# Ternary weight quantisation split between GpSimd and VectorE, with the hidden-layer scale moved into the Relu activation

A Trainium2 kernel in raw Bass, reviewed for correctness before it was run.

## The reference

~~~python
import numpy as np
import jax
import jax.numpy as jnp
def _softmax(x, axis=-1):
    return jax.nn.softmax(x, axis=axis)
def _gelu(x):
    return jax.nn.gelu(x, approximate=True)
def _silu(x):
    return jax.nn.silu(x)
def _sigmoid(x):
    return jax.nn.sigmoid(x)
def _layernorm(x, axis=-1, eps=1e-05):
    m = jnp.mean(x, axis=axis, keepdims=True)
    v = jnp.var(x, axis=axis, keepdims=True)
    return (x - m) / jnp.sqrt(v + eps)
def _scatter_add(tgt, idx, src, axis=0):
    return tgt.at[idx].add(src)
def _segment_sum(src, seg, n):
    return jax.ops.segment_sum(src, seg, n)
kernel_name = 'mk_flamingo_gated_d1_seqx_r4_1924ad'
def setup_inputs(seed: int=0):
    np.random.seed(seed)
    _w = jnp.asarray
    def _rec_inputs():
        import jax
        import jax.numpy as jnp
        _rk = jax.random.key(seed)
        x = 7.22e-05 + 1 * jax.random.normal(jax.random.fold_in(_rk, 1), (32, 128, 256), jnp.float32)
        _lenS = 128 - jax.random.randint(jax.random.fold_in(_rk, 7), (32,), 0, max(1, 128 // 4) + 1, jnp.int32)
        _lenS2 = 128 - jax.random.randint(jax.random.fold_in(_rk, 8), (32,), 0, max(1, 128 // 4) + 1, jnp.int32)
        _ctx_1024P = jax.random.normal(jax.random.fold_in(_rk, 11), (32, 16, 256), jnp.float32)
        _ctx_1024c = jax.random.dirichlet(jax.random.fold_in(_rk, 511), 0.3 * jnp.ones((16,), jnp.float32), (32, 128))
        _ctx_1024t = jnp.einsum('bsk,bkd->bsd', _ctx_1024c, _ctx_1024P)
        _ctx_1024t = _ctx_1024t * jax.lax.rsqrt(jnp.mean(jnp.square(_ctx_1024t)) + 1e-12) * 0.953939
        ctx_1024 = 4.13588e-05 + 0.999923 * (_ctx_1024t + 0.3 * jax.random.normal(jax.random.fold_in(_rk, 611), (32, 128, 256), jnp.float32))
        _g = jax.random.normal(jax.random.fold_in(_rk, 9001), (2, 1), jnp.float32)
        _g = jnp.sign(_g) * jnp.maximum(jnp.abs(_g), 1.0) + (_g == 0) * 1.0
        g_xattn = _g[0]
        g_ffn = _g[1]
        return (x, ctx_1024, g_xattn, g_ffn)
    x, ctx_1024, g_xattn, g_ffn = _rec_inputs()
    def _L0_xattn_setup():
        import jax, jax.numpy as jnp
        import numpy as np
        from jax import lax
        NUM_HEADS = 16
        DIM = 256
        BATCH = 4
        SEQ = 512
        key = jax.random.key(seed)
        ks = jax.random.split(key, 12)
        f32 = jnp.float32
        q = jax.random.normal(ks[0], (BATCH, SEQ, DIM), dtype=f32)
        k = jax.random.normal(ks[1], (BATCH, SEQ, DIM), dtype=f32)
        v = jax.random.normal(ks[2], (BATCH, SEQ, DIM), dtype=f32)
        lim = 1.0 / np.sqrt(DIM)
        Wi = jax.random.uniform(ks[3], (DIM, DIM), minval=-lim, maxval=lim, dtype=f32)
        bi = jax.random.uniform(ks[4], (DIM,), minval=-lim, maxval=lim, dtype=f32)
        Wg = jax.random.uniform(ks[5], (DIM, DIM), minval=-lim, maxval=lim, dtype=f32)
        bg = jax.random.uniform(ks[6], (DIM,), minval=-lim, maxval=lim, dtype=f32)
        Wo = jax.random.uniform(ks[7], (DIM, DIM), minval=-lim, maxval=lim, dtype=f32)
        bo = jax.random.uniform(ks[8], (DIM,), minval=-lim, maxval=lim, dtype=f32)
        A = jax.random.normal(ks[9], (DIM, DIM), dtype=f32) * 0.1
        Bm = jax.random.normal(ks[10], (DIM, DIM), dtype=f32) * 0.1
        decay = jnp.full((1, NUM_HEADS, 1), 0.9, dtype=f32)
        return dict(q=q, k=k, v=v, Wi=Wi, bi=bi, Wg=Wg, bg=bg, A=A, Bm=Bm, Wo=Wo, bo=bo, decay=decay)
    _L0_xattn_all = _L0_xattn_setup()
    _L0_xattn_in = {k: v for k, v in _L0_xattn_all.items() if k in ('Wi', 'bi', 'Wg', 'bg', 'A', 'Bm', 'Wo', 'bo', 'decay')}
    del _L0_xattn_all
    def _L0_ffn_setup():
        import jax, jax.numpy as jnp
        import numpy as np
        EPS = 1e-05
        def _quantize(W):
            gamma = jnp.mean(jnp.abs(W))
            return jnp.clip(jnp.round(W / (gamma + EPS)), -1.0, 1.0)
        key = jax.random.key(seed)
        k_x, k_w1, k_b1, k_w2, k_b2 = jax.random.split(key, 5)
        n_embd = 256
        d_ff = 4 * n_embd
        B, S = (4, 1024)
        bound1 = 1.0 / np.sqrt(n_embd)
        bound2 = 1.0 / np.sqrt(d_ff)
        x = jax.random.normal(k_x, (B, S, n_embd), dtype=jnp.float32)
        W1 = jax.random.uniform(k_w1, (d_ff, n_embd), jnp.float32, -bound1, bound1)
        b1 = jax.random.uniform(k_b1, (d_ff,), jnp.float32, -bound1, bound1)
        W2 = jax.random.uniform(k_w2, (n_embd, d_ff), jnp.float32, -bound2, bound2)
        b2 = jax.random.uniform(k_b2, (n_embd,), jnp.float32, -bound2, bound2)
        return {'x': x, 'W1': W1, 'b1': b1, 'W2': W2, 'b2': b2}
    _L0_ffn_all = _L0_ffn_setup()
    _L0_ffn_in = {k: v for k, v in _L0_ffn_all.items() if k in ('W1', 'b1', 'W2', 'b2')}
    del _L0_ffn_all
    return {'x': x, 'ctx_1024': ctx_1024, 'g_xattn': g_xattn, 'g_ffn': g_ffn, 'L0_xattn_Wi': _L0_xattn_in['Wi'], 'L0_xattn_bi': _L0_xattn_in['bi'], 'L0_xattn_Wg': _L0_xattn_in['Wg'], 'L0_xattn_bg': _L0_xattn_in['bg'], 'L0_xattn_A': _L0_xattn_in['A'], 'L0_xattn_Bm': _L0_xattn_in['Bm'], 'L0_xattn_Wo': _L0_xattn_in['Wo'], 'L0_xattn_bo': _L0_xattn_in['bo'], 'L0_xattn_decay': _L0_xattn_in['decay'], 'L0_ffn_W1': _L0_ffn_in['W1'], 'L0_ffn_b1': _L0_ffn_in['b1'], 'L0_ffn_W2': _L0_ffn_in['W2'], 'L0_ffn_b2': _L0_ffn_in['b2']}
def reference(x, ctx_1024, g_xattn, g_ffn, L0_xattn_Wi, L0_xattn_bi, L0_xattn_Wg, L0_xattn_bg, L0_xattn_A, L0_xattn_Bm, L0_xattn_Wo, L0_xattn_bo, L0_xattn_decay, L0_ffn_W1, L0_ffn_b1, L0_ffn_W2, L0_ffn_b2):
    import jax
    import jax.numpy as jnp
    def _L0_xattn_ref(q, k, v, Wi, bi, Wg, bg, A, Bm, Wo, bo, decay):
        import jax, jax.numpy as jnp
        import numpy as np
        from jax import lax
        NUM_HEADS = 16
        DIM = 256
        BATCH = 4
        SEQ = 512
        B, S, D = q.shape
        H = decay.shape[1]
        hd = D // H
        qh = jnp.moveaxis(q.reshape(B, S, H, hd), 1, 0)
        kh = jnp.moveaxis(k.reshape(B, S, H, hd), 1, 0)
        vh = jnp.moveaxis(v.reshape(B, S, H, hd), 1, 0)
        def step(carry, xs):
            r, state = carry
            qt, kt, vt = xs
            r = decay * r + kt * vt
            retained = (qt * r).reshape(B, D)
            inp = retained @ Wi.T + bi
            gate = jax.nn.sigmoid(inp @ Wg.T + bg)
            blended = gate * state + (1.0 - gate) * inp
            state = jnp.tanh(blended @ A.T + inp @ Bm.T)
            out = state @ Wo.T + bo
            return ((r, state), out)
        r0 = jnp.zeros((B, H, hd), dtype=q.dtype)
        s0 = jnp.zeros((B, D), dtype=q.dtype)
        _, outs = lax.scan(step, (r0, s0), (qh, kh, vh))
        return jnp.moveaxis(outs, 0, 1)
    def _L0_ffn_ref(x, W1, b1, W2, b2):
        import jax, jax.numpy as jnp
        import numpy as np
        EPS = 1e-05
        def _quantize(W):
            gamma = jnp.mean(jnp.abs(W))
            return jnp.clip(jnp.round(W / (gamma + EPS)), -1.0, 1.0)
        Wq1 = _quantize(W1)
        Wq2 = _quantize(W2)
        h = jax.nn.relu(jnp.einsum('bsd,fd->bsf', x, Wq1) + b1)
        out = jnp.einsum('bsf,df->bsd', h, Wq2) + b2
        return out
    x = x + jnp.tanh(g_xattn[0]) * _L0_xattn_ref(_layernorm(x, axis=-1), ctx_1024, ctx_1024, L0_xattn_Wi, L0_xattn_bi, L0_xattn_Wg, L0_xattn_bg, L0_xattn_A, L0_xattn_Bm, L0_xattn_Wo, L0_xattn_bo, L0_xattn_decay)
    x = x + jnp.tanh(g_ffn[0]) * _L0_ffn_ref(_layernorm(x, axis=-1), L0_ffn_W1, L0_ffn_b1, L0_ffn_W2, L0_ffn_b2)
    return x
_drawn_inputs = setup_inputs
def setup_inputs(seed=0):
    import zlib
    import numpy as np
    out = dict(_drawn_inputs(seed))
    spreads = {'L0_xattn_decay': (0.8999999761581421, 0.2)}
    factors = {'L0_xattn_bi': 24.025, 'L0_xattn_bg': 37.443, 'L0_ffn_b1': 22.521, 'L0_ffn_b2': 64.0}
    for name, (base, spread) in spreads.items():
        noise = np.random.default_rng([zlib.crc32(name.encode()), seed]).standard_normal(out[name].shape)
        drawn = base * np.exp(spread * noise) if base else spread * noise
        out[name] = jnp.asarray(drawn.astype(out[name].dtype))
    for name, factor in factors.items():
        out[name] = (out[name] * factor).astype(out[name].dtype)
    return out
~~~

## The kernel before

This version passed the check below.

Parts that the change does not touch are left out, as marked.

~~~python
import concourse.bass as bass
from concourse import mybir
from contextlib import ExitStack
def build(nc, x_in, ctx_in, wsq_in, w1_in, w2_in, cols_in, rows_in, out):
    f32 = mybir.dt.float32
    f32r = mybir.dt.float32r
    f16 = mybir.dt.float16
    bf16 = mybir.dt.bfloat16
    i32 = mybir.dt.int32
    ALU = mybir.AluOpType
    ACT = mybir.ActivationFunctionType
    AX = mybir.AxisListType
    P = 128
    NC, _, TILES, D = x_in.shape
    K = D // P
    B = ctx_in.shape[3]
    T = ctx_in.shape[4]
    N = B * T
    F = w1_in.shape[2] // P
    PAIRS = F // 2
    LN_EPS, Q_EPS = 1e-5, 1e-5
    STATE_SCALE = 2.0 ** 4
    OUT_SCALE = 2.0 ** 12
    NORM_SCALE = 2.0 ** 10
    WEIGHT_TOP = 2.0 ** 8
    HIDDEN_TOP = 2.0 ** 13
    HIDDEN_BOUND = float(D)
    assert K == 2 and T * B * K <= 512 and TILES * P == N and F % 2 == 0 and NC % 2 == 0
    C_BI, C_BG, C_DECAY, C_B1 = 0, K, 2 * K, 3 * K
    C_GX, C_GF = 3 * K + F, 3 * K + F + 1
    NCOLS = 3 * K + F + 2
    WI, WG, BM, WA, WO = range(5)
    ctx = ExitStack()
    with ctx:
        def sb(name, shape, dt=f32):
            return ctx.enter_context(nc.sbuf_tensor(name, shape, dt))
        def sem(name):
            return ctx.enter_context(nc.semaphore(name))
        wsq = [sb(f"wsq{n}", [P, K, D]) for n in range(5)]
        wi_hi, wi_lo = sb("wi_hi", [P, K, D], f32r), sb("wi_lo", [P, K, D], f32r)
        wg_hi, wg_lo = sb("wg_hi", [P, K, D], f32r), sb("wg_lo", [P, K, D], f32r)
        bm_hi, bm_lo = sb("bm_hi", [P, K, D], f32r), sb("bm_lo", [P, K, D], f32r)
        aw_hi, aw_lo = sb("aw_hi", [P, K, D], f32r), sb("aw_lo", [P, K, D], f32r)
        wo_scaled = sb("wo_scaled", [P, K, D])
        a_hi, a_lo = sb("a_hi", [P, K, D], f16), sb("a_lo", [P, K, D], f16)
        wo_hi, wo_lo = sb("wo_hi", [P, K, D], f16), sb("wo_lo", [P, K, D], f16)
        w1_raw, w2_raw = sb("w1_raw", [P, K, F * P]), sb("w2_raw", [P, F, D])
        w1_q, w2_q = sb("w1_q", [P, K, F * P], bf16), sb("w2_q", [P, F, D], bf16)
        below = sb("below", [P, F * D // 4])
        w_abs, unused = sb("w_abs", [P, 4, F * D // 2]), sb("unused", [P, 1])
        cols = sb("cols", [P, NCOLS])
        rows = sb("rows", [P, 2, D])
        bo_g, b2_g = sb("bo_g", [P, D]), sb("b2_g", [P, D])
        b1_s = sb("b1_s", [P, F])
        ident = sb("ident", [P, P])
        ones = sb("ones", [P, P])
        idle = sb("idle", [P, D], bf16)
        minus_half, eps = sb("minus_half", [P, TILES]), sb("eps", [P, TILES])
        mx = sb("mx", [P, 3])
        mx_t = sb("mx_t", [3, 1])
        mx_d = sb("mx_d", [3, 3])
        top = sb("top", [P, 3])
        pow2 = sb("pow2", [P, 3])
        inv = sb("inv", [P, 3])
        sc = sb("sc", [P, 8])
        S_A, S_CH, I_CH, S_WO, S_W1, S_H = (sc[:, n:n + 1] for n in range(6))
        gates = sb("gates", [P, 2])
        gate_sc = sb("gate_sc", [P, 2])
        gsum = sb("gsum", [P, 4])
        gpart = sb("gpart", [P, 2])
        thr = sb("thr", [P, 2])
        thr_n = sb("thr_n", [P, 2])
        x_norm = sb("x_norm", [P, 2, TILES, D])
        x_res = sb("x_res", [P, 2, TILES, D])
        cx = sb("cx", [P, 2, K, B, T])
        cx2 = sb("cx2", [P, K, B, T])
        keep = sb("keep", [P, K, B, T])
        r = sb("r", [P, K, B, T])
# ... lines 79 to 103 left out
        def bank(name):
            return ctx.enter_context(nc.psum_tensor(name, [P, 512], f32))
# ... lines 106 to 139 left out
        def plus(q, d):
            return (q[0], q[1] + d)
        def upto(q, per=1, k=None):
            return number(q) * per + (per if k is None else k)
        def landed(q):
            return q[0] * 16 + (q[1] // 2 + 1) * 16
        def exists(q):
            return not isinstance(q[0], int) or 0 <= q[1] < NC
        HEAD, TAIL = 4, 4
        BODIES = NC + 2
        TURNS = (BODIES - HEAD - TAIL) // 2
        def run(eng, body):
            for n in range(HEAD):
                body((0, n))
            with eng.Fori(0, TURNS) as i:
                for u in range(2):
                    body((i, HEAD + u))
            for n in range(BODIES - TAIL, BODIES):
                body((0, n))
        def stages(c):
            if not isinstance(c[0], int):
                return plus(c, 2), plus(c, 1), c, plus(c, -1), plus(c, -2)
            return tuple(plus(c, d) if exists(plus(c, d)) else None for d in (2, 1, 0, -1, -2))
        TERNARY_AT = {(0, 4): (0,), (0, 5): (1,), (0, 6): (2,), (0, 7): (3,), (1, 0): (4,), (1, 2): (5,),
                      (1, 4): (6,), (1, 6): (7,)}
        HIDDEN_SLOTS = (0, 1, 2, 4)
        def quarter(w, n):
            size = F * D // QUARTERS
            return w[:, :, :].rearrange("p k n -> p (k n)")[:, n * size:(n + 1) * size]
        def step_cols(j):
            return slice(j * B, (j + 1) * B)
        QUARTERS = 4
        PREP = ["zero", "keep", "mx", "mx_t", "mx_d", "bound", "top", "inv", "s_a", "sc", "a_lo", "bm_lo", "aw_lo", "gates_out",
                "gpart", "gmean", "thr", "thr_n"]
        PREP += [f"{step}{n}" for n in range(2 * QUARTERS) for step in ("below", "sign")]
        done = {name: n + 1 for n, name in enumerate(PREP)}
        PPREP = ["wi", "wg", "wo_scaled", "wo"]
        pdone = {name: n + 1 for n, name in enumerate(PPREP)}
        APREP = ["gates", "wi", "wg", "a", "bm", "aw", "sums", "wo"]
        APREP += [f"w1_q{n}" for n in range(QUARTERS)]
        adone = {name: n + 1 for n, name in enumerate(APREP)}
        block = ctx.enter_context(nc.Block())
        @block.sync
        def _(sp):
            def load_norm(q):
                if exists(plus(q, -2)):
                    sp.wait_ge(xh1_set, upto(plus(q, -2)))
                    sp.wait_ge(squared, upto(plus(q, -2)))
                sp.dma_start(x_norm[:, q[1] % 2, :, :], x_in[number(q)]).then_inc(x_norm_in[q[1] % 2], 16)
                sp.dma_start(cx[:, q[1] % 2, :, :, :], ctx_in[number(q)]).then_inc(cx_in[q[1] % 2], 16)
            load_norm((0, 0))
            for n in (WA, WG, BM):
                sp.dma_start(wsq[n][:, :, :], wsq_in[n]).then_inc(wsq_in_s[n], 16)
            load_norm((0, 1))
            sp.dma_start(rows[:, :, :], rows_in).then_inc(rows_in_s, 16)
            sp.dma_start(w1_raw[:, :, :], w1_in).then_inc(w1_in_s, 16)
            sp.dma_start(w2_raw[:, :, :], w2_in).then_inc(w2_in_s, 16)
            def store(q):
                sp.wait_ge(y_set, upto(q))
# ... lines 199 to 214 left out
        def _(pool):
            nc.gpsimd.memset(idle[:, :], 0.0).then_inc(idle_set, 1)
            nc.gpsimd.memset(ident[:, :], 0.0).then_inc(const_set, 1)
            nc.gpsimd.memset(ones[:, :], 1.0).then_inc(const_set, 1)
            nc.gpsimd.memset(minus_half[:, :], -0.5)
            nc.gpsimd.memset(eps[:, :], LN_EPS).then_inc(const_set, 1)
            nc.gpsimd.memset(state[:, 1, :, N - B:N], 0.0).then_inc(const_set, 1)
            pool.wait_ge(const_set, 4)
            nc.gpsimd.affine_select(out=ident[:, :], in_=ident[:, :], compare_op=ALU.not_equal, fill=1.0,
                                    base=0, pattern=[[-1, P]], channel_multiplier=1).then_inc(const_set, 1)
            def rstd1_of(q):
                pool.wait_ge(mean1, upto(q))
                nc.gpsimd.tensor_tensor(ve1[:, :], mv1[:, :, 1], eps[:, :], ALU.add).then_inc(vare1, 1)
                pool.wait_ge(vare1, upto(q))
                if exists(plus(q, -1)):
                    pool.wait_ge(xh1_set, upto(plus(q, -1)))
                nc.gpsimd.tensor_tensor(rs1[:, :], ve1[:, :], minus_half[:, :], ALU.pow).then_inc(rstd1, 1)
            def low(name, whole, high, part):
                pool.wait_ge(act_prep, adone[name])
                high = high[:, :, :] if high.dtype == f16 else high[:, :, :].bitcast(f32)
                nc.gpsimd.tensor_tensor(part[:, :, :], whole[:, :, :], high, ALU.subtract).then_inc(pool_prep, 1)
            rstd1_of((0, 0))
            low("wi", wsq[WI], wi_hi, wi_lo)
            low("wg", wsq[WG], wg_hi, wg_lo)
            rstd1_of((0, 1))
            pool.wait_ge(dve_prep, done["sc"])
            nc.gpsimd.tensor_scalar(wo_scaled[:, :, :], wsq[WO][:, :, :], S_WO, None, ALU.mult).then_inc(pool_prep, 1)
            pool.wait_ge(pool_prep, pdone["wo_scaled"])
            low("wo", wo_scaled, wo_hi, wo_lo)
            def body(c):
                norm, project, chain, attend, ffn = stages(c)
                if attend:
                    pool.wait_ge(x_res_in[attend[1] % 2], landed(attend))
                    if isinstance(c[0], int) and c[1] == 1:
                        pool.wait_ge(dve_prep, done["gates_out"])
                    if exists(plus(attend, -1)):
                        pool.wait_ge(x1_set, upto(plus(attend, -1)))
                    nc.gpsimd.tensor_tensor(x_bo[:, :, :], x_res[:, attend[1] % 2, :, :],
                                            bo_g[:, :].unsqueeze(1).to_broadcast([P, TILES, D]), ALU.add).then_inc(x_bo_set, 1)
                if norm:
                    rstd1_of(norm)
                if attend:
                    pool.wait_ge(mean2, upto(attend))
                    nc.gpsimd.tensor_tensor(ve2[:, :], mv2[:, :, 1], eps[:, :], ALU.add).then_inc(vare2, 1)
                    pool.wait_ge(vare2, upto(attend))
                    nc.gpsimd.tensor_tensor(rs2[:, :], ve2[:, :], minus_half[:, :], ALU.pow).then_inc(rstd2, 1)
                    if exists(plus(attend, -2)):
                        pool.wait_ge(y_set, upto(plus(attend, -2)))
                    nc.gpsimd.tensor_tensor(x1_b2[:, attend[1] % 2, :, :], x1[:, :, :],
                                            b2_g[:, :].unsqueeze(1).to_broadcast([P, TILES, D]), ALU.add).then_inc(x1_b2_set, 1)
            run(pool, body)
        @block.scalar
        def _(act):
            act.dma_start(wsq[WI][:, :, :], wsq_in[WI]).then_inc(wsq_in_s[WI], 16)
            act.dma_start(cols[:, :], cols_in).then_inc(cols_in_s, 16)
            act.dma_start(wsq[WO][:, :, :], wsq_in[WO]).then_inc(wsq_in_s[WO], 16)
            act.wait_ge(const_set, 4)
            nc.scalar.activation(unused[:, :], ones[:, 0:1], ACT.Sigmoid)
            act.wait_ge(cols_in_s, 16)
            nc.scalar.activation(gates[:, :], cols[:, C_GX:C_GX + 2], ACT.Tanh).then_inc(act_prep, 1)
            def square(q):
                act.wait_ge(cx_in[q[1] % 2], landed(q))
                if exists(plus(q, -1)):
                    act.wait_ge(r_set, upto(plus(q, -1)))
                nc.scalar.activation(cx2[:, :, :, :], cx[:, q[1] % 2, :, :, :], ACT.Square).then_inc(squared, 1)
            square((0, 0))
            act.wait_ge(wsq_in_s[WI], 16)
            nc.scalar.copy(wi_hi[:, :, :], wsq[WI][:, :, :]).then_inc(act_prep, 1)
            act.wait_ge(wsq_in_s[WG], 16)
            nc.scalar.copy(wg_hi[:, :, :], wsq[WG][:, :, :]).then_inc(act_prep, 1)
            def ret_high(q):
                act.wait_ge(ret_set, upto(q))
                nc.scalar.copy(ret_hi[:, :, :], ret[:, :, :]).then_inc(ret_hi_set, 1)
            def inp_out(q):
                act.wait_ge(inp_sum, upto(q))
                for m in range(K):
                    last = nc.scalar.activation(inp[:, m, :], inp_ps[:, m * N:(m + 1) * N], ACT.Identity,
                                                bias=cols[:, C_BI + m:C_BI + m + 1])
                last.then_inc(inp_set, 1)
                act.wait_ge(inp_set, upto(q))
                nc.scalar.copy(inp_hi[:, :, :], inp[:, :, :]).then_inc(inp_hi_set, 1)
            def gate_out(q):
                act.wait_ge(gate_sum, upto(q))
                for m in range(K):
                    last = nc.scalar.activation(gate[:, q[1] % 2, m, :], ret_ps[:, m * N:(m + 1) * N], ACT.Sigmoid,
                                                bias=cols[:, C_BG + m:C_BG + m + 1])
                last.then_inc(gate_set, 1)
            def rest_high(q):
                act.wait_ge(rest_set, upto(q))
                nc.scalar.copy(rest_hi[:, :, :], rest[:, :, :]).then_inc(rest_hi_set, 1)
            def state_high(q):
                act.wait_ge(state_set, upto(q, T))
                nc.scalar.mul(s_hi[:, :, :], state[:, q[1] % 2, :, :], OUT_SCALE).then_inc(s_hi_set, 1)
            def normed_high(q):
                act.wait_ge(xh2_t, upto(q))
                nc.scalar.mul(xt_hi[:, q[1] % 2, :, :], att_ps[:, :].rearrange("p (k n) -> p k n", k=K), NORM_SCALE).then_inc(xt_hi_set, 1)
            def hidden(q, p):
                act.wait_ge(hid_sum, upto(q, PAIRS, p + 1))
                if p >= 2:
                    act.wait_ge(h_lo_set, upto(q, PAIRS, p - 1))
                elif exists(plus(q, -1)):
                    act.wait_ge(h_lo_set, upto(plus(q, -1), PAIRS, PAIRS + p - 1))
                for u in range(2):
                    last = nc.scalar.activation(hid[:, p % 2, u, :], hid_ps[p % 2][:, u * N:(u + 1) * N], ACT.Relu,
                                                bias=b1_s[:, 2 * p + u:2 * p + u + 1])
                last.then_inc(hid_set, 1)
            def hidden_high(q, p):
                act.wait_ge(hid_set, upto(q, PAIRS, p + 1))
                nc.scalar.copy(h_hi[:, 2 * p:2 * p + 2, :], hid[:, p % 2, :, :]).then_inc(h_hi_set, 1)
            def tanh_step(q, j):
                act.wait_ge(step_sum, upto(q, T, j + 1))
                nc.scalar.activation(state[:, q[1] % 2, :, step_cols(j)],
                                     pre_ps[q[1] % 2][:, :].rearrange("p (k n) -> p k n", k=K)[:, :, step_cols(j)],
                                     ACT.Tanh, scale=I_CH).then_inc(state_set, 1)
            def half_sum(n):
                w = (w1_raw[:, :, :].rearrange("p k n -> p (k n)") if n < 2 else
                     w2_raw[:, :, :].rearrange("p f n -> p (f n)"))
                act.wait_ge(w1_in_s if n < 2 else w2_in_s, 16)
                size = F * D // 2
                return nc.scalar.activation(w_abs[:, n, :], w[:, n % 2 * size:(n % 2 + 1) * size], ACT.Abs,
                                            accum_out=gsum[:, n:n + 1])
            def scaled_high(high, weight, by):
                act.wait_ge(wsq_in_s[weight], 16)
                nc.scalar.mul(high[:, :, :], wsq[weight][:, :, :], by).then_inc(act_prep, 1)
            ret_high((0, 0))
            square((0, 1))
            act.wait_ge(dve_prep, done["s_a"])
            scaled_high(a_hi, WA, S_A)
            inp_out((0, 0))
            act.wait_ge(dve_prep, done["sc"])
            scaled_high(bm_hi, BM, S_CH)
            scaled_high(aw_hi, WA, S_CH)
# ... lines 347 to 350 left out
            def body(c):
# ... lines 352 to 355 left out
                for j in range(T):
# ... lines 357 to 370 left out
                    if j == 6:
                        if project:
                            rest_high(project)
                        if attend:
                            normed_high(attend)
                    if peeled == 0:
                        if j == 0:
                            half_sum(2)
                        if j == 1:
                            half_sum(3).then_inc(act_prep, 1)
                        if j == 2:
                            scaled_high(wo_hi, WO, S_WO)
                    for n in TERNARY_AT.get((peeled, j), ()):
                        if n < QUARTERS:
                            act.wait_ge(dve_prep, done[f"sign{n}"])
                            nc.scalar.mul(quarter(w1_q, n), quarter(w1_raw, n), S_W1).then_inc(act_prep, 1)
            run(act, body)
        @block.vector
        def _(dve):
            def prep(name, ins):
                ins.then_inc(dve_prep, 1)
                dve.wait_ge(dve_prep, done[name])
            def norm_stats(q):
                dve.wait_ge(x_norm_in[q[1] % 2], landed(q))
                for t in range(TILES):
                    last = nc.vector.bn_stats(st1[:, t, :], x_norm[:, q[1] % 2, t, :])
                last.then_inc(stats1, 1)
                dve.wait_ge(stats1, upto(q))
# ... lines 399 to 410 left out
            def scan(q):
# ... lines 412 to 419 left out
                nc.vector.tensor_tensor_scan(r[:, :, :, :].rearrange("p k b t -> p (k b t)"),
                                             keep[:, :, :, :].rearrange("p k b t -> p (k b t)"),
                                             cx2[:, :, :, :].rearrange("p k b t -> p (k b t)"),
                                             0.0, ALU.mult, ALU.add).then_inc(r_set, 1)
            def retain(q):
                dve.wait_ge(xh1_t, upto(q))
                dve.wait_ge(r_set, upto(q))
                nc.vector.tensor_tensor(ret[:, :, :].rearrange("p k (t b) -> p k t b", t=T),
                                        ret_ps[:, :].rearrange("p (k t b) -> p k t b", k=K, t=T),
                                        r[:, :, :, :].rearrange("p k b t -> p k t b"), ALU.mult).then_inc(ret_set, 1)
            def ret_low(q):
                dve.wait_ge(ret_hi_set, upto(q))
# ... lines 432 to 446 left out
            def gated_state(q, j):
# ... lines 448 to 459 left out
                nc.vector.scalar_tensor_tensor(out=m_hi[:, :, :], in0=before, scalar=STATE_SCALE, in1=now,
                                               op0=ALU.mult, op1=ALU.mult).then_inc(m_hi_set, 1)
                nc.vector.scalar_tensor_tensor(out=m_all[:, :, :], in0=before, scalar=STATE_SCALE, in1=now,
                                               op0=ALU.mult, op1=ALU.mult).then_inc(m_all_set, 1)
                dve.wait_ge(m_all_set, upto(q, T, j + 1))
                nc.vector.tensor_tensor(m_lo[:, :, :], m_all[:, :, :], m_hi[:, :, :], ALU.subtract).then_inc(m_lo_set, 1)
            def state_low(q):
                dve.wait_ge(s_hi_set, upto(q))
                nc.vector.scalar_tensor_tensor(out=s_lo[:, :, :], in0=state[:, q[1] % 2, :, :], scalar=OUT_SCALE,
                                               in1=s_hi[:, :, :], op0=ALU.mult, op1=ALU.subtract).then_inc(s_lo_set, 1)
            def residual(q):
                dve.wait_ge(x_bo_set, upto(q))
# ... lines 472 to 474 left out
                nc.vector.scalar_tensor_tensor(out=x1[:, :, :], in0=att_ps[:, :].rearrange("p (t d) -> p t d", t=TILES),
                                               scalar=gate_sc[:, 0:1], in1=x_bo[:, :, :],
                                               op0=ALU.mult, op1=ALU.add).then_inc(x1_set, 1)
            def x1_stats(q):
                dve.wait_ge(x1_set, upto(q))
# ... lines 480 to 493 left out
            def normed_low(q):
                dve.wait_ge(xt_hi_set, upto(q))
                nc.vector.scalar_tensor_tensor(out=xt_lo[:, q[1] % 2, :, :], in0=att_ps[:, :].rearrange("p (k n) -> p k n", k=K),
                                               scalar=NORM_SCALE, in1=xt_hi[:, q[1] % 2, :, :],
                                               op0=ALU.mult, op1=ALU.subtract).then_inc(xt_lo_set, 1)
            def hidden_low(q, p):
                dve.wait_ge(h_hi_set, upto(q, PAIRS, p + 1))
                nc.vector.tensor_tensor(h_lo[:, 2 * p:2 * p + 2, :], hid[:, p % 2, :, :],
                                        h_hi[:, 2 * p:2 * p + 2, :], ALU.subtract).then_inc(h_lo_set, 1)
            def finish(q):
# ... lines 504 to 507 left out
                nc.vector.scalar_tensor_tensor(out=y[:, q[1] % 2, :, :], in0=y_ps[:, :].rearrange("p (t d) -> p t d", t=TILES),
                                               scalar=gate_sc[:, 1:2], in1=x1_b2[:, q[1] % 2, :, :],
                                               op0=ALU.mult, op1=ALU.add).then_inc(y_set, 1)
            def scaled_low(name, high, part, weight, by):
                dve.wait_ge(act_prep, adone[name])
                high = high[:, :, :] if high.dtype == f16 else high[:, :, :].bitcast(f32)
                prep(f"{name}_lo", nc.vector.scalar_tensor_tensor(out=part[:, :, :], in0=wsq[weight][:, :, :],
# ... lines 515 to 529 left out
            dve.wait_ge(wsq_in_s[WO], 16)
            prep("mx", nc.vector.tensor_reduce(mx[:, 1:2], wsq[WO][:, :, :], AX.XY, ALU.max, apply_absolute_value=True))
            retain((0, 0))
            dve.wait_ge(pe_prep, 1)
            prep("mx_t", nc.vector.tensor_reduce(mx_t[:, :], att_ps[0:3, 0:P], AX.X, ALU.max))
            prep("mx_d", nc.vector.tensor_scalar(mx_d[:, :], ident[0:3, 0:3], mx_t[:, :], None, ALU.mult))
            ret_low((0, 0))
            dve.wait_ge(pe_prep, 2)
            nc.vector.tensor_scalar(top[:, 0:2], y_ps[:, 0:2], 2.0 ** -60, None, ALU.max)
            prep("bound", nc.vector.tensor_scalar(top[:, 2:3], y_ps[:, 2:3], HIDDEN_BOUND, None, ALU.add))
            prep("top", nc.vector.tensor_scalar(pow2[:, :].bitcast(i32), top[:, :].bitcast(i32), 0x7F800000, None,
                                                ALU.bitwise_and))
            prep("inv", nc.vector.reciprocal(inv[:, :], pow2[:, :]))
            prep("s_a", nc.vector.tensor_scalar(S_A, inv[:, 0:1], WEIGHT_TOP, None, ALU.mult))
            nc.vector.tensor_scalar(S_CH, inv[:, 0:1], WEIGHT_TOP * STATE_SCALE, None, ALU.mult)
            nc.vector.tensor_scalar(I_CH, pow2[:, 0:1], 1.0 / (WEIGHT_TOP * STATE_SCALE), None, ALU.mult)
            nc.vector.tensor_scalar(S_WO, inv[:, 1:2], WEIGHT_TOP, None, ALU.mult)
            nc.vector.tensor_scalar(S_W1, inv[:, 2:3], HIDDEN_TOP / NORM_SCALE, None, ALU.mult)
            prep("sc", nc.vector.tensor_scalar(S_H, inv[:, 2:3], HIDDEN_TOP, None, ALU.mult))
            norm_stats((0, 1))
            norm_mean((0, 1))
            scaled_low("a", a_hi, a_lo, WA, S_A)
            inp_low((0, 0))
            scaled_low("bm", bm_hi, bm_lo, BM, S_CH)
            scaled_low("aw", aw_hi, aw_lo, WA, S_CH)
            dve.wait_ge(act_prep, adone["gates"])
            nc.vector.tensor_scalar(gate_sc[:, 0:1], pow2[:, 1:2], 1.0 / (WEIGHT_TOP * OUT_SCALE), gates[:, 0:1],
                                    ALU.mult, ALU.mult)
            nc.vector.tensor_scalar(gate_sc[:, 1:2], pow2[:, 2:3], 1.0 / HIDDEN_TOP, gates[:, 1:2], ALU.mult, ALU.mult)
            nc.vector.tensor_scalar(b1_s[:, :], cols[:, C_B1:C_B1 + F], S_H, None, ALU.mult)
            dve.wait_ge(rows_in_s, 16)
            nc.vector.tensor_scalar(b2_g[:, :], rows[:, 1, :], gates[:, 1:2], None, ALU.mult)
            prep("gates_out", nc.vector.tensor_scalar(bo_g[:, :], rows[:, 0, :], gates[:, 0:1], None, ALU.mult))
            norm_apply((0, 1))
            rest_all((0, 0))
            scan((0, 1))
            rest_low((0, 0))
            def sums_of_partition():
                dve.wait_ge(act_prep, adone["sums"])
                prep("gpart", nc.vector.tensor_reduce(gpart[:, :], gsum[:, :].rearrange("p (w h) -> p w h", w=2),
                                                                  AX.X, ALU.add))
            def threshold():
                dve.wait_ge(pe_prep, 3)
                prep("gmean", nc.vector.tensor_scalar(thr[:, :], y_ps[:, 0:2], 1.0 / (F * P * D), Q_EPS,
                                                      ALU.mult, ALU.add))
                prep("thr", nc.vector.tensor_scalar(thr[:, :], thr[:, :], 0.5, None, ALU.mult))
                prep("thr_n", nc.vector.tensor_scalar(thr_n[:, :], thr[:, :], -1.0, None, ALU.mult))
            def ternary(n):
                w, piece = n // QUARTERS, n % QUARTERS
                raw = quarter((w1_raw, w2_raw)[w], piece)
                prep(f"below{n}", nc.vector.tensor_scalar(below[:, :], raw, thr_n[:, w:w + 1], None, ALU.is_lt))
                prep(f"sign{n}", nc.vector.scalar_tensor_tensor(out=raw if w == 0 else quarter(w2_q, piece), in0=raw,
                                                                scalar=thr[:, w:w + 1], in1=below[:, :],
                                                                op0=ALU.is_gt, op1=ALU.subtract))
            def body(c):
                norm, project, chain, attend, ffn = stages(c)
                peeled = c[1] if isinstance(c[0], int) else None
                for j in range(T):
                    if chain:
                        gated_state(chain, j)
                    if j == 0:
                        if norm:
                            norm_stats(norm)
                        if attend:
                            state_low(attend)
# ... lines 595 to 646 left out
        def _(pe):
# ... lines 648 to 657 left out
            def normed_t(q):
                pe.wait_ge(xh1_set, upto(q))
                for t in range(TILES):
                    for k in range(K):
# ... lines 662 to 664 left out
            def inp_product(q):
                pe.wait_ge(ret_lo_set, upto(q))
                parts(lambda m: inp_ps[:, m * N:(m + 1) * N], wi_hi, wi_lo, ret_hi, ret_lo).then_inc(inp_sum, 1)
            def gate_product(q):
                pe.wait_ge(inp_lo_set, upto(q))
                parts(lambda m: ret_ps[:, m * N:(m + 1) * N], wg_hi, wg_lo, inp_hi, inp_lo).then_inc(gate_sum, 1)
            def from_inp(q, m):
                if m == 0 and exists(plus(q, -2)):
                    pe.wait_ge(state_set, upto(plus(q, -2), T))
                parts(lambda m: pre_ps[q[1] % 2][:, m * N:(m + 1) * N], bm_hi, bm_lo, inp_hi, inp_lo,
                      start=True, stop=False, blocks=(m,))
            def from_rest(q):
                pe.wait_ge(rest_lo_set, upto(q))
                parts(lambda m: pre_ps[q[1] % 2][:, m * N:(m + 1) * N], aw_hi, aw_lo, rest_hi, rest_lo,
                      start=False, stop=False)
            def step(q, j):
                pe.wait_ge(m_hi_set, upto(q, T, j + 1))
                for m in range(K):
                    for k in range(K):
                        for w in (a_hi, a_lo):
                            nc.tensor.matmul(pre_ps[q[1] % 2][:, m * N + j * B:m * N + (j + 1) * B],
                                             w[:, k, m * P:(m + 1) * P], m_hi[:, k, :],
                                             start=False, stop=False, skip_group_check=True)
                pe.wait_ge(m_lo_set, upto(q, T, j + 1))
                for m in range(K):
                    for k in range(K):
# ... lines 691 to 694 left out
            def output_product(q, t):
                if t == 0:
                    pe.wait_ge(s_lo_set, upto(q))
                cut = slice(t * P, (t + 1) * P)
                terms = [(s, w, k) for k in range(K) for s, w in ((s_hi, wo_hi), (s_hi, wo_lo), (s_lo, wo_hi))]
# ... lines 700 to 704 left out
            def x1_t(q):
                pe.wait_ge(xh2_set, upto(q))
                for t in range(TILES):
                    for k in range(K):
# ... lines 709 to 711 left out
            def hidden_product(q, p):
                if p == 0:
                    pe.wait_ge(xt_lo_set, upto(q))
                if p >= 2:
                    pe.wait_ge(hid_set, upto(q, PAIRS, p - 1))
                elif exists(plus(q, -1)):
                    pe.wait_ge(hid_set, upto(plus(q, -1), PAIRS, PAIRS + p - 1))
                par = q[1] % 2
                for u in range(2):
                    cut = slice((2 * p + u) * P, (2 * p + u + 1) * P)
                    terms = [(v, k) for k in range(K) for v in (xt_hi, xt_lo)]
                    for n, (v, k) in enumerate(terms):
                        last = nc.tensor.matmul(hid_ps[p % 2][:, u * N:(u + 1) * N], w1_q[:, k, cut], v[:, par, k, :],
                                                start=n == 0, stop=n == len(terms) - 1)
                last.then_inc(hid_sum, 1)
            def y_product(q, f):
                if f == 0 and exists(plus(q, -1)):
                    pe.wait_ge(y_set, upto(plus(q, -1)))
                pe.wait_ge(h_lo_set, upto(q, PAIRS, f // 2 + 1))
                for t in range(TILES):
                    for h in (h_hi, h_lo):
                        last = nc.tensor.matmul(y_ps[:, t * D:(t + 1) * D], h[:, f, t * P:(t + 1) * P], w2_q[:, f, :],
                                                start=f == 0 and t == 0 and h is h_hi,
                                                stop=f == F - 1 and h is h_lo, skip_group_check=True)
                if f == F - 1:
                    last.then_inc(y_sum, 1)
            def keep_warm(n):
                for _ in range(n):
                    nc.tensor.matmul(hid_ps[1][:, 0:D], idle[:, 0:P], idle[:, :], start=True, stop=True)
            WARM = {"start": 38, "mx": 6, "top": 4, "inp": 16, "bm": 8}
            WARM_STEP = (4, 4)
            pe.wait_ge(idle_set, 1)
            keep_warm(WARM["start"])
            pe.wait_ge(const_set, 5)
            normed_t((0, 0))
            pe.wait_ge(dve_prep, done["mx"])
            nc.tensor.transpose(att_ps[0:3, 0:P], mx[:, :], ident[:, :]).then_inc(pe_prep, 1)
            keep_warm(WARM["mx"])
            pe.wait_ge(dve_prep, done["mx_d"])
            nc.tensor.matmul(y_ps[:, 0:3], ones[0:3, :], mx_d[:, :], start=True, stop=True).then_inc(pe_prep, 1)
            keep_warm(WARM["top"])
            pe.wait_ge(pool_prep, pdone["wi"])
            inp_product((0, 0))
            keep_warm(WARM["inp"])
            pe.wait_ge(pool_prep, pdone["wg"])
            gate_product((0, 0))
            pe.wait_ge(dve_prep, done["bm_lo"])
            from_inp((0, 0), 0)
            from_inp((0, 0), 1)
            keep_warm(WARM["bm"])
            pe.wait_ge(dve_prep, done["aw_lo"])
            from_rest((0, 0))
            def body(c):
                norm, project, chain, attend, ffn = stages(c)
                peeled = c[1] if isinstance(c[0], int) else None
                for j in range(T):
                    if chain:
                        step(chain, j)
                    if ffn and j < PAIRS:
                        if peeled == 2 and j == 0:
                            pe.wait_ge(act_prep, adone[f"w1_q{QUARTERS - 1}"])
                        hidden_product(ffn, j)
                    if j == 0 and project:
                        normed_t(project)
                    if j < TILES and attend:
                        if peeled == 1 and j == 0:
                            pe.wait_ge(pool_prep, pdone["wo"])
                        output_product(attend, j)
                    if j == 2 and project:
                        inp_product(project)
                    if j == 4 and project:
                        gate_product(project)
                    if ffn:
                        if peeled == 2 and j == 3:
                            pe.wait_ge(dve_prep, done[f"sign{2 * QUARTERS - 1}"])
                        for f in {3: (0, 1), 4: (2,), 5: (3, 4, 5), 6: (6, 7)}.get(j, ()):
                            y_product(ffn, f)
                    if j == 5 and attend:
                        x1_t(attend)
                    if project:
# ... lines 792 to 796 left out
                    if peeled == 0 and j == 2:
                        pe.wait_ge(dve_prep, done["gpart"])
                        nc.tensor.matmul(y_ps[:, 0:2], ones[:, :], gpart[:, :], start=True,
                                         stop=True).then_inc(pe_prep, 1)
# ... lines 801 to 803 left out
def kernel(x, ctx_1024, g_xattn, g_ffn, L0_xattn_Wi, L0_xattn_bi, L0_xattn_Wg, L0_xattn_bg, L0_xattn_A,
# ... lines 805 to 808 left out
    P, T = 128, 8
    x, ctx = np.asarray(x), np.asarray(ctx_1024)
    B, S, D = x.shape
    NC, K, TILES = S // T, D // P, T * B // P
    STEPS = T // TILES
# ... lines 814 to 832 left out
    args = [nc.dram_tensor(n, a.shape, mybir.dt.from_np(a.dtype), kind="ExternalInput").ap() for n, a in arrays.items()]
    args.append(nc.dram_tensor("y_out", (NC, P, TILES, D), mybir.dt.float32, kind="ExternalOutput").ap())
# ... lines 835 to 838 left out
~~~

## The change

The change shortens the weight quantisation that runs beside the first two recurrent chunks. GpSimd now computes the "below minus threshold" masks for all eight quarters into a full-size `below` buffer, and VectorE makes one pass per quarter that writes ternary values straight into `w1_q` and `w2_q`. ScalarE no longer rescales `w1_q`; the power-of-two factor `S_HP` becomes the `scale` of the hidden Relu. The schedule in `TERNARY_AT` moves one slot later, and a few more warm-up matmuls keep TensorE busy.

~~~diff
--- before.py
+++ after.py
@@ -45,9 +45,9 @@
         a_hi, a_lo = sb("a_hi", [P, K, D], f16), sb("a_lo", [P, K, D], f16)
         wo_hi, wo_lo = sb("wo_hi", [P, K, D], f16), sb("wo_lo", [P, K, D], f16)
         w1_raw, w2_raw = sb("w1_raw", [P, K, F * P]), sb("w2_raw", [P, F, D])
         w1_q, w2_q = sb("w1_q", [P, K, F * P], bf16), sb("w2_q", [P, F, D], bf16)
-        below = sb("below", [P, F * D // 4])
+        below = sb("below", [P, 2 * F * D])
         w_abs, unused = sb("w_abs", [P, 4, F * D // 2]), sb("unused", [P, 1])
         cols = sb("cols", [P, NCOLS])
         rows = sb("rows", [P, 2, D])
         bo_g, b2_g = sb("bo_g", [P, D]), sb("b2_g", [P, D])
@@ -62,9 +62,9 @@
         top = sb("top", [P, 3])
         pow2 = sb("pow2", [P, 3])
         inv = sb("inv", [P, 3])
         sc = sb("sc", [P, 8])
-        S_A, S_CH, I_CH, S_WO, S_W1, S_H = (sc[:, n:n + 1] for n in range(6))
+        S_A, S_CH, I_CH, S_WO, S_HP, S_H = (sc[:, n:n + 1] for n in range(6))
         gates = sb("gates", [P, 2])
         gate_sc = sb("gate_sc", [P, 2])
         gsum = sb("gsum", [P, 4])
         gpart = sb("gpart", [P, 2])
@@ -159,25 +159,27 @@
         def stages(c):
             if not isinstance(c[0], int):
                 return plus(c, 2), plus(c, 1), c, plus(c, -1), plus(c, -2)
             return tuple(plus(c, d) if exists(plus(c, d)) else None for d in (2, 1, 0, -1, -2))
-        TERNARY_AT = {(0, 4): (0,), (0, 5): (1,), (0, 6): (2,), (0, 7): (3,), (1, 0): (4,), (1, 2): (5,),
-                      (1, 4): (6,), (1, 6): (7,)}
+        TERNARY_AT = {(0, 5): (0,), (0, 6): (1,), (0, 7): (2,), (1, 0): (3,), (1, 1): (4,), (1, 3): (5,),
+                      (1, 5): (6,), (1, 7): (7,)}
         HIDDEN_SLOTS = (0, 1, 2, 4)
         def quarter(w, n):
             size = F * D // QUARTERS
             return w[:, :, :].rearrange("p k n -> p (k n)")[:, n * size:(n + 1) * size]
+        def below_of(n):
+            size = F * D // QUARTERS
+            return below[:, n * size:(n + 1) * size]
         def step_cols(j):
             return slice(j * B, (j + 1) * B)
         QUARTERS = 4
         PREP = ["zero", "keep", "mx", "mx_t", "mx_d", "bound", "top", "inv", "s_a", "sc", "a_lo", "bm_lo", "aw_lo", "gates_out",
                 "gpart", "gmean", "thr", "thr_n"]
-        PREP += [f"{step}{n}" for n in range(2 * QUARTERS) for step in ("below", "sign")]
+        PREP += [f"sign{n}" for n in range(2 * QUARTERS)]
         done = {name: n + 1 for n, name in enumerate(PREP)}
-        PPREP = ["wi", "wg", "wo_scaled", "wo"]
+        PPREP = ["wi", "wg", "wo_scaled", "wo"] + [f"below{n}" for n in range(2 * QUARTERS)]
         pdone = {name: n + 1 for n, name in enumerate(PPREP)}
         APREP = ["gates", "wi", "wg", "a", "bm", "aw", "sums", "wo"]
-        APREP += [f"w1_q{n}" for n in range(QUARTERS)]
         adone = {name: n + 1 for n, name in enumerate(APREP)}
         block = ctx.enter_context(nc.Block())
         @block.sync
         def _(sp):
@@ -239,9 +241,14 @@
             rstd1_of((0, 1))
             pool.wait_ge(dve_prep, done["sc"])
             nc.gpsimd.tensor_scalar(wo_scaled[:, :, :], wsq[WO][:, :, :], S_WO, None, ALU.mult).then_inc(pool_prep, 1)
             pool.wait_ge(pool_prep, pdone["wo_scaled"])
-            low("wo", wo_scaled, wo_hi, wo_lo)
+            def find_below(lo, hi):
+                pool.wait_ge(dve_prep, done["thr_n"])
+                for n in range(lo, hi):
+                    w, piece = n // QUARTERS, n % QUARTERS
+                    nc.gpsimd.tensor_scalar(below_of(n), quarter((w1_raw, w2_raw)[w], piece), thr_n[:, w:w + 1],
+                                            None, ALU.is_lt).then_inc(pool_prep, 1)
             def body(c):
                 norm, project, chain, attend, ffn = stages(c)
                 if attend:
                     pool.wait_ge(x_res_in[attend[1] % 2], landed(attend))
@@ -252,8 +259,13 @@
                     nc.gpsimd.tensor_tensor(x_bo[:, :, :], x_res[:, attend[1] % 2, :, :],
                                             bo_g[:, :].unsqueeze(1).to_broadcast([P, TILES, D]), ALU.add).then_inc(x_bo_set, 1)
                 if norm:
                     rstd1_of(norm)
+                if isinstance(c[0], int) and c[1] == 0:
+                    low("wo", wo_scaled, wo_hi, wo_lo)
+                    find_below(0, 6)
+                if isinstance(c[0], int) and c[1] == 1:
+                    find_below(6, 8)
                 if attend:
                     pool.wait_ge(mean2, upto(attend))
                     nc.gpsimd.tensor_tensor(ve2[:, :], mv2[:, :, 1], eps[:, :], ALU.add).then_inc(vare2, 1)
                     pool.wait_ge(vare2, upto(attend))
@@ -315,9 +327,9 @@
                 elif exists(plus(q, -1)):
                     act.wait_ge(h_lo_set, upto(plus(q, -1), PAIRS, PAIRS + p - 1))
                 for u in range(2):
                     last = nc.scalar.activation(hid[:, p % 2, u, :], hid_ps[p % 2][:, u * N:(u + 1) * N], ACT.Relu,
-                                                bias=b1_s[:, 2 * p + u:2 * p + u + 1])
+                                                bias=b1_s[:, 2 * p + u:2 * p + u + 1], scale=S_HP)
                 last.then_inc(hid_set, 1)
             def hidden_high(q, p):
                 act.wait_ge(hid_set, upto(q, PAIRS, p + 1))
                 nc.scalar.copy(h_hi[:, 2 * p:2 * p + 2, :], hid[:, p % 2, :, :]).then_inc(h_hi_set, 1)
@@ -379,12 +391,8 @@
                         if j == 1:
                             half_sum(3).then_inc(act_prep, 1)
                         if j == 2:
                             scaled_high(wo_hi, WO, S_WO)
-                    for n in TERNARY_AT.get((peeled, j), ()):
-                        if n < QUARTERS:
-                            act.wait_ge(dve_prep, done[f"sign{n}"])
-                            nc.scalar.mul(quarter(w1_q, n), quarter(w1_raw, n), S_W1).then_inc(act_prep, 1)
             run(act, body)
         @block.vector
         def _(dve):
             def prep(name, ins):
@@ -543,9 +551,9 @@
             prep("s_a", nc.vector.tensor_scalar(S_A, inv[:, 0:1], WEIGHT_TOP, None, ALU.mult))
             nc.vector.tensor_scalar(S_CH, inv[:, 0:1], WEIGHT_TOP * STATE_SCALE, None, ALU.mult)
             nc.vector.tensor_scalar(I_CH, pow2[:, 0:1], 1.0 / (WEIGHT_TOP * STATE_SCALE), None, ALU.mult)
             nc.vector.tensor_scalar(S_WO, inv[:, 1:2], WEIGHT_TOP, None, ALU.mult)
-            nc.vector.tensor_scalar(S_W1, inv[:, 2:3], HIDDEN_TOP / NORM_SCALE, None, ALU.mult)
+            nc.vector.tensor_scalar(S_HP, inv[:, 2:3], HIDDEN_TOP / NORM_SCALE, None, ALU.mult)
             prep("sc", nc.vector.tensor_scalar(S_H, inv[:, 2:3], HIDDEN_TOP, None, ALU.mult))
             norm_stats((0, 1))
             norm_mean((0, 1))
             scaled_low("a", a_hi, a_lo, WA, S_A)
@@ -576,11 +584,11 @@
                 prep("thr_n", nc.vector.tensor_scalar(thr_n[:, :], thr[:, :], -1.0, None, ALU.mult))
             def ternary(n):
                 w, piece = n // QUARTERS, n % QUARTERS
                 raw = quarter((w1_raw, w2_raw)[w], piece)
-                prep(f"below{n}", nc.vector.tensor_scalar(below[:, :], raw, thr_n[:, w:w + 1], None, ALU.is_lt))
-                prep(f"sign{n}", nc.vector.scalar_tensor_tensor(out=raw if w == 0 else quarter(w2_q, piece), in0=raw,
-                                                                scalar=thr[:, w:w + 1], in1=below[:, :],
+                dve.wait_ge(pool_prep, pdone[f"below{n}"])
+                prep(f"sign{n}", nc.vector.scalar_tensor_tensor(out=quarter((w1_q, w2_q)[w], piece), in0=raw,
+                                                                scalar=thr[:, w:w + 1], in1=below_of(n),
                                                                 op0=ALU.is_gt, op1=ALU.subtract))
             def body(c):
                 norm, project, chain, attend, ffn = stages(c)
                 peeled = c[1] if isinstance(c[0], int) else None
@@ -738,9 +746,9 @@
             def keep_warm(n):
                 for _ in range(n):
                     nc.tensor.matmul(hid_ps[1][:, 0:D], idle[:, 0:P], idle[:, :], start=True, stop=True)
             WARM = {"start": 38, "mx": 6, "top": 4, "inp": 16, "bm": 8}
-            WARM_STEP = (4, 4)
+            WARM_STEP = (6, 4)
             pe.wait_ge(idle_set, 1)
             keep_warm(WARM["start"])
             pe.wait_ge(const_set, 5)
             normed_t((0, 0))
@@ -768,9 +776,9 @@
                     if chain:
                         step(chain, j)
                     if ffn and j < PAIRS:
                         if peeled == 2 and j == 0:
-                            pe.wait_ge(act_prep, adone[f"w1_q{QUARTERS - 1}"])
+                            pe.wait_ge(dve_prep, done[f"sign{QUARTERS - 1}"])
                         hidden_product(ffn, j)
                     if j == 0 and project:
                         normed_t(project)
                     if j < TILES and attend:
~~~

## The check

The check is the build for the chip, then a run in the instruction-level simulator with its race detector on. The run must end, and the outputs must be finite and agree with the reference within bounds. The ways it can end:

A. it passes
B. a data race: two accesses to the same memory (SBUF, PSUM or DRAM) that nothing orders, a PSUM bank conflict among them
C. a semaphore race: a wait that different increments can meet, or an increment or clear that is not ordered with a wait and can change what the wait sees
D. deadlock or hang: instructions wait on each other for ever, whether the build finds the cycle, the simulator stops, or the run times out
E. NaN or inf turns up in an output or on the way
F. wrong values: finite, but they differ from the reference by more than the check allows
G. a read of memory that was never written or still holds another tile's data, or an access out of bounds
H. the build refuses the kernel: no space, an operand or instruction that the hardware rules do not allow, or a check of the builder such as low-precision accumulation
I. the chip stops the program with an error

## The review, before the run

Sizes: D=256, K=2, N=256, F=8, NC=16, so a quarter is 512 elements.

**Masks (`below`).** Eight quarters of 512 need 4096 columns, and `[P, 2 * F * D]` has exactly 4096. Pool writes each slice once. DVE reads it after `dve.wait_ge(pool_prep, pdone[f"below{n}"])`. No slice is reused, so there is no write-after-read hazard.

**SBUF space.** `below` grows from 2 to 16 KiB per partition. Counting the visible tensors and estimating the hidden ones gives roughly 172 KiB. The SBUF page of the Trainium skill puts the usable space near 208 KiB.

**`pool_prep` counts.** The order is wi 1, wg 2, wo_scaled 3, wo 4, below0..7 5..12. Pool issues wi, wg and wo_scaled in the prologue, wo and below0–5 in body 0, and below6–7 in body 1. That matches the list. Both `isinstance(c[0], int)` branches run once, because the loop passes a non-integer.

**`dve_prep` and `act_prep` counts.** PREP has 18 names, then sign0..7 at 19..26. `TERNARY_AT` visits 0..7 in order with none missing. `act_prep` ends at 8 (`wo`), and no visible wait still asks for `w1_q`.

**Inputs to Pool.** `w1_raw` and `w2_raw` land before ScalarE's `half_sum`. That precedes "sums", "gpart" and "thr_n", and Pool waits for `done["thr_n"]`. The raw weights are no longer overwritten in place.

**Deadlock.** This area deserves the least trust, because VectorE now also waits on Pool for the masks in mid-body.
- `ternary(0)` at (0,5) needs below0. Pool must first finish `rstd1_of((0,2))`, then `low("wo")` (ScalarE at body 0, j=2), then see thr_n.
- The old schedule ran `ternary(0)` at (0,4), so the unchanged threshold code comes no later than that. ScalarE at j=2 needs, among others, earlier recurrence steps.
- `rstd1_of` needs `mean1` for the norm chunk, whose call in the VectorE body is not shown. Pool's order puts `rstd1` before `rstd2`, and TensorE's `x1_t` at j=5 needs the normalised x1. So `norm_mean` very probably comes before the ternary slot of j=5.
- `ternary(6)` at (1,5) has the same dependence on `mean1` of chunk 3. `ternary(3)` to `ternary(5)` need only Pool's body 0.
- Pool's later `rstd2` waits behind below6–7, which need only thr_n, so no cycle forms there.

**`w1_q` and `w2_q` to TensorE.** The first `hidden_product`, in body 2, waits for `sign3`; `y_product` waits for `sign7`. VectorE is now the sole writer of `w1_q`, so `dve_prep` is the right semaphore.

**Lost ScalarE waits.** ScalarE no longer waits on the sign counts. It still sees `S_HP` through its wait on `done["sc"]`. It sees `b1_s` through later VectorE increments such as `rest_set`, and through `hid_sum` after `xt_lo_set`.

**`wo` path.** The wait for `wo_scaled` stays ahead of the moved `low("wo")`. TensorE's body 1 still waits for `pdone["wo"]`.

**Warm-up.** `keep_warm` writes `hid_ps[1]`; the first real use is in body 2 with `start=True`. Two more matmuls per step change nothing, provided the hidden call stays inside the peeled bodies.

**Numerics.** `hid_ps` holds NORM_SCALE·z. Times `inv*HIDDEN_TOP/NORM_SCALE` this is z·S_H, which matches `b1_s`. The factor is a power of two, and ±1 and 0 are exact in bf16. The ternary formula is unchanged.

**Legality.** Pool already ran `tensor_scalar` with a pointer scalar; `is_lt` is the new operator. All operands are in SBUF. The Relu takes pointer scale and bias, which the ScalarE page allows.

Chances: A 0.87, B 0.03, C 0.01, D 0.04, E 0.005, F 0.01, G 0.005, H 0.025, I 0.005.

Forecast: A

## The result

The version passed the check.

## Which parts matter

Each of these was run through the same check:

- the change without its part at lines 580 to 772 (from `prep(f"below{n}", nc.vector.tensor_scalar(below[:, :], raw, thr_n[:, w`) of the kernel before: was refused by the build ("AssertionError: tensor_scalar free size mismatch: AP[0] has 4096 elements per partition, AP[1] has 512 elements per partition /   line 653, in _: run(dve, body) /   line 153, in run: body((0, n))")

## Why

The version passed. What follows is why the riskiest places hold. Unless a run is named, each slip described was not run.

**Mask buffer.** `find_below` puts six quarters in the queue in body 0 and never waits for VectorE to consume one. That is safe only because each quarter owns a slice. With D=256 and F=8 a quarter is 512 elements, and `below = sb("below", [P, 2 * F * D])` holds eight of them, 4096. VectorE reads a slice only after `dve.wait_ge(pool_prep, pdone[f"below{n}"])`. A single 512-wide buffer would have let GpSimd overwrite a mask still being read.

The run with lines 580 to 772 as before confirms the sizes. The old operand `below[:, :]`, taken from the new buffer, has 4096 elements against a 512-element quarter, and the build refused it. Had the sizes matched, `done["below0"]` would have been missing next, since PREP no longer lists it. Buffer and consumer therefore have to change together.

**`pool_prep` counts.** PPREP is wi 1, wg 2, wo_scaled 3, wo 4, below0 to below7 5 to 12. GpSimd issues wi, wg and wo_scaled before its bodies. In body 0 it calls `low("wo", ...)` and then `find_below(0, 6)`, and in body 1 `find_below(6, 8)`. Swapping the two calls of body 0 would have let a mask increment satisfy TensorE's `pe.wait_ge(pool_prep, pdone["wo"])` before `wo_lo` was written. VectorE's waits for below0 to below5 would each have been met one increment late, not early.

**`dve_prep` counts.** Eighteen names come before sign0, so sign3 is 22 and sign7 is 26. `TERNARY_AT` lists 0 to 7 in rising order. TensorE waits for `sign{QUARTERS - 1}` before `hidden_product` in body 2. The sign7 wait before `y_product` already existed.

**Raw weights.** GpSimd does not wait for the weight loads itself. ScalarE's `half_sum` does, and the chain "sums", "gpart", the TensorE product, "thr_n" leads to `pool.wait_ge(dve_prep, done["thr_n"])`. VectorE now writes `w1_q` and leaves `w1_raw` alone. Keeping `out=raw` for w == 0 would have left `w1_q` unwritten once ScalarE's copy was removed.

**Waiting cycle.** In GpSimd's body, `rstd1_of(norm)` comes before the masks, and `rstd2` after them. In body 0, VectorE's first ternary is at j=5, while ScalarE makes `wo_hi` at j=2. GpSimd needs `mean1` of chunk 2 before below0 in body 0 and `mean1` of chunk 3 before below6 in body 1, and VectorE wants each of these masks at j=5. VectorE's statistics for those chunks start at j=0 of the same body. The call of `norm_mean` is left out, so the run's completion settles this, not the printed lines.

**Scale.** `hid_ps` holds 2^10 times the product. `S_HP` is `inv * HIDDEN_TOP / NORM_SCALE`, and the bias `b1_s` is b1 times `inv * HIDDEN_TOP`, so both terms reach the Relu in one unit. ScalarE waited for `done["sc"]` long before. Adding the scale while still multiplying `w1_q` by it would have applied the factor twice.

**Not settled.** Only one part was run separately. No run separates the new `WARM_STEP`, the later `TERNARY_AT` slots or the move of `low("wo", ...)`, so whether each is needed or helps speed is open.

## On a chip

The Trainium skill's page "SBUF — State Buffer" says that a VectorE instruction with two SBUF inputs and a GpSimd instruction that reads SBUF exclude each other. The ternary passes and the masks may therefore run one after another on a chip, which affects time and not values. Nothing shown reports a chip run or a timing.

## The review in hindsight

The review was right, and the deciding step was numbering `pool_prep` and `dve_prep` in issue order across the prologue and the peeled bodies. It also checked that each mask has its own slice: "No slice is reused, so there is no write-after-read hazard."

It looked at what ScalarE lost when its waits on the sign counts went away, and found other orderings for `S_HP` and `b1_s`. A reader who checks only the added lines would miss that.

Its deadlock argument for the `mean1` of chunks 2 and 3 says `norm_mean` "very probably" comes before the slot of j=5. That rests on left-out lines, and the review marked it as the least trusted place. The figure of 172 KiB was an estimate; the build's acceptance shows only that the tensors fit.

## What to carry to other kernels

When work moves to another engine that runs ahead of its consumer, count the slots it fills without waiting: either each piece has its own slice, or the producer must wait for the consumer. Renumber every counting semaphore in issue order, and check waits that were deleted as closely as waits that were added. A buffer's new size and every operand taken from it belong to one change; here the build refused the mixture of old consumer and new buffer.
